# A change to a kernel

A Trainium2 kernel in Tile. Each change is traced through the code before it is run; then its result is given, and at the end why.

## The inputs

The reference program's inputs, by name, type and shape:

~~~text
x: float32 [4, 1024, 1024]
fside_BxSxS_0: float32 [4, 1024, 1024]
cond_512: float32 [4, 256]
L0_cond_w: float32 [1024]
L0_cond_u: float32 [1024]
L0_ffn_workspace: float32 [16, 1024]
L0_ffn_compete_w: float32 [16, 1024]
L0_ffn_compete_b: float32 [16]
L0_ffn_write_w: float32 [1024, 1024]
L0_ffn_write_b: float32 [1024]
L0_ffn_in_proj_w: float32 [3072, 1024]
L0_ffn_in_proj_b: float32 [3072]
L0_ffn_out_proj_w: float32 [1024, 1024]
L0_ffn_out_proj_b: float32 [1024]
L0_ffn_ig_w: float32 [1, 1024]
L0_ffn_ig_b: float32 [1]
L0_ffn_norm_pre_w: float32 [1024]
L0_ffn_norm_post_w: float32 [1024]
~~~

## The kernel

This version passes the check below. Parts that the changes do not touch are left out, as marked.

~~~python
import math
from contextlib import ExitStack
import concourse.bass as bass
import concourse.tile as tile
from concourse import mybir
from concourse.bass import ts
from concourse.masks import make_identity
from concourse._compat import with_exitstack
F32 = mybir.dt.float32
U32 = mybir.dt.uint32
AF = mybir.ActivationFunctionType
ALU = mybir.AluOpType
AX = mybir.AxisListType
PSUM = bass.MemoryType.PSUM
DRAM = bass.MemoryType.DRAM
P = 128
B, L, D = 4, 1024, 1024
S, K, NB = 16, 4, 2
H = 16
HD = D // H
NK = D // P
NT = L // P
NJ = H // 2
R = B * S
C = H * S
EPS = 1e-6
EXP_CLAMP = math.exp(30.0)
DEN_MIN = 1e-8
DEN_MAX = 3e38
GAP_MIN = 1e-9
EXP_LN_SET = 6
SCALE = 1.0 / math.sqrt(HD)
# ... lines 33 to 58 left out
):
    nc = tc.nc
    TD = cond.shape[1]
    dram = ctx.enter_context(tc.tile_pool(name="dram", bufs=1, space=DRAM))
    const = ctx.enter_context(tc.tile_pool(name="const", bufs=1))
    small = ctx.enter_context(tc.tile_pool(name="small", bufs=4))
    rows = [dram.tile([B * L, D], F32, name=f"rows{n}") for n in range(NB)]
    turned_rows = [dram.tile([NT, P, NK, P], F32, name=f"turned_rows{b}") for b in range(B)]
    pin = tc.keep_in_program_order
    def move(dst, src):
        pin(nc.sync.dma_start(dst, src))
    weights = ctx.enter_context(tc.tile_pool(name="weights", bufs=1))
    def wide(name):
        return weights.tile([P, 2, D], F32, tag="wide", bufs=9, name=name)
    def load_rows(w, n, name):
        wj = wide(name)
        move(wj, w[ts(n, 2 * P), :].rearrange("(j p) d -> p j d", p=P))
        return wj
    def load_kv(n, blk):
        j2, w = n // 2, (wk, wv)[n % 2]
        wj = wide(f"wkv{blk}_{n}")
        move(wj, w[ts(j2, 2)].rearrange("j p k c -> p j (k c)"))
        return wj.rearrange("p j (k c) -> p j k c", c=P)
    wo_next, ww_sb, wkv = [], [], []
    def load_ahead(blk, n):
        if blk == 0:
            if n < 4:
                wo_next.append(load_rows(wo, n, f"wp{n}"))
                return
            n -= 4
        if n < 4:
            ww_sb.append(load_rows(ww, n, f"ww{blk}_{n}"))
        else:
            wkv.append(load_kv(n - 4, blk))
    rc_stack = ExitStack()
    rc = rc_stack.enter_context(tc.tile_pool(name="rec_const", bufs=1))
    cond_sb = rc.tile([P, B, TD], F32, name="cond_sb")
    nc.sync.dma_start(cond_sb, cond.partition_broadcast(P))
    w_sb = rc.tile([P, NK], F32, name="w_sb")
    nc.sync.dma_start(w_sb, w_decay)
    ident = const.tile([P, P], F32, name="ident")
    make_identity(nc, ident)
    minus_half = const.tile([P, 1], F32, name="minus_half")
    nc.gpsimd.memset(minus_half, -0.5)
    logits = const.tile([P, L], F32, name="logits")
    nc.gpsimd.memset(logits, 0.0)
    first_row = const.tile([P, 1], F32, name="first_row")
    npost_bc = const.tile([P, D], F32, name="npost_bc")
    cb_col = const.tile([P, 1], F32, name="cb_col")
# ... lines 108 to 111 left out
    npre_sb = const.tile([P, NK], F32, name="npre_sb")
    nc.sync.dma_start(npre_sb, npre)
    cw_sb = const.tile([P, NK, S], F32, name="cw_sb")
# ... lines 115 to 118 left out
    bq_sb = const.tile([P, NJ], F32, name="bq_sb")
    nc.sync.dma_start(bq_sb, bq)
    kv_bias = const.tile([P, NJ, 2], F32, name="kv_bias")
# ... lines 122 to 124 left out
    def load_exp_ln():
        return nc.scalar.add_instruction(
            mybir.InstLoadActFuncSet(
                name=nc.get_next_instruction_name(),
                engine=mybir.EngineType.Activation,
                act_func_set_id=EXP_LN_SET,
            )
        )
    load_exp_ln()
    def inv_rms(total, parts, n, name):
        mean = small.tile([P, n], F32, tag=f"mean{n}", name=f"mean_{name}")
        nc.vector.tensor_scalar(mean[:parts], total, 1.0 / D, EPS, ALU.mult, ALU.add)
        r = small.tile([P, n], F32, tag=f"inv{n}", name=f"inv_{name}")
        nc.gpsimd.tensor_tensor(
            r[:parts], mean[:parts], minus_half[:parts].to_broadcast([parts, n]), ALU.pow
        )
        return r
    lhs = rc.tile([P, NK + 1, 2, S], F32, name="lhs")
# ... lines 143 to 145 left out
    spread = rc.tile([P, B, 2, S], F32, name="spread")
# ... lines 147 to 151 left out
    npost_col = const.tile([P, NK], F32, name="npost_col")
    bo_col = const.tile([P, NK], F32, name="bo_col")
    cw_pad = const.tile([P, NK, 2 * S], F32, name="cw_pad")
    nc.gpsimd.memset(cw_pad, 0.0)
    cw_next = cw_pad[:, :, :S]
    wo_cw = const.tile([P, NJ, S], F32, name="wo_cw")
    u_sb = rc.tile([P, NK], F32, name="u_sb")
    nc.sync.dma_start(u_sb, u)
    decay = rc.tile([P, B, NK], F32, name="decay")
    log_gap = rc.tile([P, B, NK], F32, name="log_gap")
    clamp_gap = rc.tile([P, B, NK], F32, name="clamp_gap")
    turn = rc.tile([P, B, NK], F32, name="turn")
    gain = rc.tile([P, B], F32, name="gain")
    half_log_gain = rc.tile([P, B], F32, name="half_log_gain")
    twice_root = rc.tile([P, B], F32, name="twice_root")
    plus_half = rc.tile([P, 1], F32, name="plus_half")
    minus_ident = rc.tile([P, P], F32, name="minus_ident")
    nc.scalar.activation(w_sb, w_sb, AF.Exp)
    nc.scalar.activation(w_sb, w_sb, AF.Exp, scale=-1.0)
    tf = rc.tile([P, B], F32, name="tf")
    nc.vector.tensor_reduce(tf, cond_sb, AX.X, ALU.add)
    nc.scalar.activation(tf, tf, AF.Exp, scale=-1.0)
    nc.vector.tensor_scalar_add(tf, tf, 1.0)
    nc.vector.reciprocal(tf, tf)
    half = rc.tile([P, B], F32, name="half")
# ... lines 177 to 187 left out
    gap = rc.tile([P, B * NK], F32, name="gap")
# ... lines 189 to 196 left out
    with tc.tile_pool(name="rec", bufs=1) as rec, tc.tile_pool(
        name="rec_ps", bufs=1, space=PSUM
    ) as rec_ps:
        columns = rec_ps.tile([P, 512], F32, name="columns")
# ... lines 201 to 203 left out
        raw = rec_ps.tile([P, L], F32, name="raw")
        def load(i):
            kf = rec.tile([P, L], F32, tag="kf", bufs=4, name=f"kf_{i}")
            move(kf, ft[i // NK, ts(i % NK, P), :])
            return kf
        HK = NK // 2
        gate = {}
        def load_gates(n):
            gate[n] = rec.tile([P, HK, L], F32, tag="gate", bufs=3, name=f"gate{n}")
            for k in range(HK):
                move(gate[n][:, k, :], xt[n // 2, ts(n % 2 * HK + k, P), :])
        def gates(n):
            pin(nc.scalar.activation(gate[n], gate[n], AF.Sigmoid))
            pin(load_exp_ln())
        def gate_of(i):
            return gate[i // HK][:, i % HK, :]
        def terms_exp(i, kf):
            b, k = i // NK, i % NK
            ek = rec.tile([P, L], F32, tag="ek", bufs=2, name=f"ek_{i}")
            pin(nc.scalar.activation(ek, kf, AF.Exp, bias=log_gap[:, b, k : k + 1]))
            return ek
        def terms(i, kf, ek):
            b, k = i // NK, i % NK
            pin(nc.gpsimd.tensor_scalar(ek, ek, clamp_gap[:, b, k : k + 1], 0.0, ALU.min, ALU.max))
            ekv = rec.tile([P, L], F32, tag="ekv", bufs=2, name=f"ekv_{i}")
            pin(nc.gpsimd.tensor_tensor(ekv, ek, kf, ALU.mult))
            return ekv
        def own_exp(i, kf):
            own = rec_ps.tile([P, L], F32, tag="own", bufs=1, name=f"own_{i}")
            pin(nc.scalar.activation(own, kf, AF.Exp, bias=u_sb[:, i % NK : i % NK + 1]))
            return own
        def scan(dst, src, i, start, back):
            dec = dec_ps[:, i // NK, i % NK : i % NK + 1].to_broadcast([P, dst.shape[1]])
            way = slice(None, None, -1) if back else slice(None)
            pin(
                nc.vector.tensor_tensor_scan(
                    dst[:, way], dec, src[:, way], start, ALU.mult, ALU.add
                )
            )
        def sums_a(i, ek, ekv):
            b, k = i // NK, i % NK
            both = rec.tile([P, 2, L], F32, tag="both", bufs=2, name=f"both_{i}")
            scan(both[:, 0, :], ek, i, 0.0, False)
            scan(both[:, 1, :], ekv, i, 0.0, False)
            edge = edge_ps[:, i % 8, :]
            pin(nc.vector.tensor_scalar_mul(edge, both[:, :, L - 1], turn[:, b, k : k + 1]))
            den = both[:, 0, :]
            scan(den, den, i, edge[:, 0:1], True)
            return both, edge
        def den_sum(both, own):
            den = both[:, 0, :]
            pin(nc.vector.scalar_tensor_tensor(den, own, EXP_CLAMP, den, ALU.min, ALU.add))
        def own_value(i, kf, own):
            ov = rec.tile([P, L], F32, tag="ov", bufs=1, name=f"ov_{i}")
            pin(nc.vector.scalar_tensor_tensor(ov, own, EXP_CLAMP, kf, ALU.min, ALU.mult))
            return ov
        def add_negated(num_ps, src, first, halves=(0, 1)):
            for h in halves:
                pin(
                    nc.tensor.matmul(
                        num_ps[:, ts(h, 512)],
                        minus_ident,
                        src[:, ts(h, 512)],
                        start=first,
                        stop=not first,
                    )
                )
        def floor(both):
            den = both[:, 0, :]
            pin(nc.gpsimd.tensor_scalar(den, den, DEN_MAX, DEN_MIN, ALU.min, ALU.max))
        def numerator(i, both, edge):
            num = both[:, 1, :]
            scan(num, num, i, edge[:, 1:2], True)
        def numerator_half(i, both, edge, h):
            num = both[:, 1, ts(h, 512)]
            scan(num, num, i, edge[:, 1:2] if h else both[:, 1, 512:513], True)
        def guess(i, both):
            quo = rec.tile([P, L], F32, tag="quo", bufs=2, name=f"quo_{i}")
            b = i // NK
            pin(nc.scalar.activation(quo, both[:, 0, :], AF.Ln))
            pin(
                nc.scalar.activation(
                    quo, quo, AF.Exp, scale=-1.0, bias=half_log_gain[:, b : b + 1]
                )
            )
            return quo
        def gated(i, both, quo):
            xk = gate_of(i)
            den = both[:, 0, :]
            pin(nc.gpsimd.tensor_tensor(den, den, quo, ALU.mult))
            pin(nc.gpsimd.tensor_tensor(xk, xk, quo, ALU.mult))
        every = slice(0, L)
        def newton(i, both, quo, num_ps, part=every):
            b = i // NK
            pin(
                nc.vector.scalar_tensor_tensor(
                    both[:, 0, part],
                    both[:, 0, part],
                    twice_root[:, b : b + 1],
                    num_ps[:, part],
                    ALU.subtract,
                    ALU.mult,
                )
            )
        def product(i, both, engine, part=every):
            xk = gate_of(i)[:, part]
            pin(engine.tensor_tensor(xk, xk, both[:, 0, part], ALU.mult))
        def square(i, quo, part=every):
            pin(nc.scalar.activation(quo[:, part], gate_of(i)[:, part], AF.Square))
        def contract(i, src, w, halves=(0, 1)):
            b, k = i // NK, i % NK
            rows_b = slice(32 * b, 32 * b + 32)
            for h in halves:
                pin(
                    nc.tensor.matmul(
                        raw[rows_b, ts(h, 512)],
                        lhs[:, w].rearrange("p h s -> p (h s)"),
                        src[:, ts(h, 512)],
                        start=(k == 0 and w == k),
                        stop=(k == NK - 1 and w == NK),
                    )
                )
        def turn_half(i, stage, h):
            xk = gate_of(i)
            ptr = rec_ps.tile([P, 4, P], F32, tag="ptr", bufs=1, name=f"ptr_{i}_{h}")
            for q in range(4):
                pin(nc.tensor.transpose(ptr[:, q, :], xk[:, ts(4 * h + q, P)], ident))
            pin(nc.scalar.copy(stage[:, 4 * h : 4 * h + 4, :], ptr))
        def staged(i):
            return rec.tile([P, NT, P], F32, tag="stage", bufs=1, name=f"stage_{i}")
        def send(i, stage):
            b, k = i // NK, i % NK
            pin(
                nc.scalar.dma_start(
                    rows[0][ts(b, L), ts(k, P)].rearrange("(t p) c -> p t c", p=P), stage
                )
            )
        def store_turned(i):
            b, k = i // NK, i % NK
            move(
                turned_rows[b][:, :, k, :].rearrange("t p c -> p t c"),
                gate_of(i).rearrange("p (t c) -> p t c", c=P),
            )
        def store(i):
            stage = staged(i)
            for h in range(2):
                turn_half(i, stage, h)
            send(i, stage)
        N = B * NK
        kf, ek, ekv, both, edge, own, quo, num_ps = {}, {}, {}, {}, {}, {}, {}, {}
# ... lines 354 to 358 left out
        ek[0] = terms_exp(0, kf[0])
        ek[1] = terms_exp(1, kf[1])
        ekv[0] = terms(0, kf[0], ek[0])
        for i in range(N):
# ... lines 363 to 377 left out
            if older:
                contract(i - 2, quo[i - 2], NK)
                store(i - 2)
            if past:
                gated(i - 1, both[i - 1], quo[i - 1])
            if i + 1 < N:
                ekv[i + 1] = terms(i + 1, kf[i + 1], ek[i + 1])
            den_sum(both[i], own[i])
            floor(both[i])
            if past:
                newton(i - 1, both[i - 1], quo[i - 1], num_ps[i - 1])
                product(i - 1, both[i - 1], nc.gpsimd)
                store_turned(i - 1)
            ov = own_value(i, kf[i], own[i])
            num_ps[i] = rec_ps.tile([P, L], F32, tag="num", bufs=1, name=f"num_{i}")
            add_negated(num_ps[i], ov, True)
            if i < N - 1:
                numerator(i, both[i], edge[i])
            else:
                for h in (1, 0):
                    numerator_half(i, both[i], edge[i], h)
            quo[i] = guess(i, both[i])
            if i + 2 < N:
                ek[i + 2] = terms_exp(i + 2, kf[i + 2])
            if past:
                square(i - 1, quo[i - 1])
                contract(i - 1, gate_of(i - 1), (i - 1) % NK)
            if i < N - 1:
                add_negated(num_ps[i], both[i][:, 1, :], False)
        i = N - 1
        gated(i, both[i], quo[i])
        for h in (1, 0):
            add_negated(num_ps[i], both[i][:, 1, :], False, (h,))
        contract(i - 1, quo[i - 1], NK)
        store(i - 1)
        for h in (1, 0):
            newton(i, both[i], quo[i], num_ps[i], ts(h, 512))
        for h in (1, 0):
            product(i, both[i], nc.vector, ts(h, 512))
            square(i, quo[i], ts(h, 512))
        store_turned(i)
        for h in (1, 0):
            contract(i, gate_of(i), NK - 1, (h,))
            contract(i, quo[i], NK, (h,))
        nc.gpsimd.tensor_tensor(
            cw_next, cw_sb, npost_col.unsqueeze(2).to_broadcast([P, NK, S]), ALU.mult
        )
        raw_sb = rec.tile([P, L], F32, tag="ek", bufs=2, name="raw_sb")
        sq = rec_ps.tile([P, L], F32, tag="own", bufs=1, name="sq")
        mean = rec.tile([P, L], F32, tag="ekv", bufs=2, name="mean_sq")
        root = rec.tile([P, L], F32, tag="ek", bufs=2, name="root")
        eps_col = rc.tile([P, 1], F32, name="eps_col")
        nc.gpsimd.memset(eps_col, EPS)
        spread_cols = spread.rearrange("p b h s -> p (b h s)")
        for h in (1, 0):
            part = ts(h, 512)
            pin(nc.vector.tensor_copy(raw_sb[:, part], raw[:, part]))
            pin(nc.tensor.matmul(sq[:, part], spread_cols, raw_sb[:, part], start=True, stop=True))
            if h == 1:
                stage = staged(i)
                turn_half(i, stage, 0)
        for h in (1, 0):
            part = ts(h, 512)
            pin(
                nc.scalar.activation(root[:, part], sq[:, part], AF.Ln, scale=1.0 / D, bias=eps_col)
            )
            pin(nc.scalar.activation(root[:, part], root[:, part], AF.Exp, scale=-0.5))
            pin(
                nc.vector.tensor_scalar(
                    mean[:, part], sq[:, part], -0.5 / D, -0.5 * EPS, ALU.mult, ALU.add
                )
            )
        turn_half(i, stage, 1)
        send(i, stage)
        for h in (1, 0):
            part = ts(h, 512)
            pin(nc.vector.tensor_tensor(mean[:, part], mean[:, part], root[:, part], ALU.mult))
            pin(nc.vector.tensor_tensor(mean[:, part], mean[:, part], root[:, part], ALU.mult))
            pin(
                nc.vector.scalar_tensor_tensor(
                    root[:, part], mean[:, part], 1.5, root[:, part], ALU.add, ALU.mult
                )
            )
            pin(nc.vector.tensor_tensor(logits[:, part], root[:, part], raw_sb[:, part], ALU.mult))
    rc_stack.close()
    keep = ctx.enter_context(tc.tile_pool(name="keep", bufs=1))
    slots = keep.tile([R, D], F32, name="slots")
    score_bias = keep.tile([P, B, C + S], F32, name="score_bias")
    nc.gpsimd.memset(score_bias[:, :, C:], 0.0)
    bias_rows = keep.tile([P, D], F32, name="bias_rows")
    nc.gpsimd.memset(bias_rows, 0.0)
    stack = keep.tile([P, S], F32, name="stack")
    nc.vector.tensor_reduce(
        stack, ident.rearrange("p (q e) -> p e q", q=4)[:, :S, :], AX.X, ALU.add
    )
    work = ctx.enter_context(tc.tile_pool(name="work", bufs=1))
    wps = ctx.enter_context(tc.tile_pool(name="work_ps", bufs=1, space=PSUM))
    def row(name, parts=P):
        return work.tile([parts, D], F32, tag="row", bufs=5, name=name)
    def trow(name, parts=P):
        return work.tile([parts, D], F32, tag="trow", bufs=3, name=name)
    def fat(name):
        return work.tile([P, D], F32, tag="fat", bufs=2, name=name)
    def half_row(name):
        return work.tile([P, 2 * C + S], F32, tag="half", bufs=2, name=name)[:, : D // 2]
    def bank(tag, name, bufs=2):
        return wps.tile([P, 512], F32, tag=tag, bufs=bufs, name=name)
    def turned(name):
        return wps.tile([P, 4, P], F32, tag="tr", bufs=2, name=name)
    def turn_output_weights(wot, groups):
        for n in groups:
            jb, h = n // 2, n % 2
            pt = turned(f"pwt{jb}_{h}")
            for q in range(4):
                pin(
                    nc.tensor.transpose(
                        pt[:, q, :], wo_next[jb // 2][:, jb % 2, ts(4 * h + q, P)], ident
                    )
                )
            pin(nc.scalar.copy(wot[:, 4 * h : 4 * h + 4, ts(jb, P)], pt))
    def project(wot, sums, n):
        acc = bank("psc", f"acc{n}")
        for o in (0, 2, 4, 6, 1, 3, 5, 7):
            pin(
                nc.tensor.matmul(
                    acc[ts(o // 2, 2 * S), :],
                    cw_pad[:, o, :],
                    wot[:, o, ts(n, 512)],
                    start=(o % 2 == 0),
                    stop=(o % 2 == 1),
                )
            )
        pin(nc.scalar.copy(sums[:, ts(n, 512)], acc))
    def finish_projection(sums):
        pc = bank("aux", "pc", 1)
        for jb in range(NJ):
            pin(
                nc.tensor.matmul(
                    pc[:, ts(jb, S)], sums[:, ts(jb, P)], stack, start=True, stop=True
                )
            )
        pin(nc.scalar.copy(wo_cw.rearrange("p j s -> p (j s)"), pc[:, :P]))
    def write_slots(blk, begin_loads, begin):
        def small_tile(shape, name, dtype=F32):
            return small.tile(shape, dtype, tag=name, bufs=1, name=f"{name}{blk}")
        first, last = blk == 0, blk == NB - 1
        wb_bc = row(f"wb_bc{blk}", R)
        move(wb_bc, wb.partition_broadcast(R))
        if first:
            wot = work.tile([P, B, NK, C + S], F32, tag="km", name="wot")
            wot = wot.rearrange("p b k c -> p (b k c)")[:, : NK * D]
            wot = wot.rearrange("p (o f) -> p o f", f=D)
            sums = fat("sums")
            turn_output_weights(wot, range(8))
        if first:
            pin(nc.vector.tensor_scalar_add(logits, logits, cb_col))
        best = small_tile([P, 8], "best")
        pin(nc.vector.max(best, logits))
        where = small_tile([P, 8], "where", U32)
        pin(nc.vector.max_index(where, best, logits))
        at = small_tile([P, K], "at", U32)
        pin(nc.vector.tensor_scalar_add(at, where[:, :K], first_row))
        neg = small_tile([P, 1], "neg")
        pin(nc.vector.tensor_scalar_mul(neg, best[:, 0:1], -1.0))
        wgt = small_tile([P, K], "wgt")
        den = small_tile([P, 1], "wgt_den")
        pin(nc.scalar.activation(wgt, best[:, :K], AF.Exp, bias=neg, accum_out=den))
        pin(nc.vector.reciprocal(den, den))
        pin(nc.vector.tensor_scalar_mul(wgt, wgt, den))
        got = []
        for k in range(K):
            got.append((trow if k < 3 else row)(f"got{blk}_{k}"))
            nc.gpsimd.indirect_dma_start(
                out=got[k],
                out_offset=None,
                in_=rows[blk][:],
                in_offset=bass.IndirectOffsetOnAxis(ap=at[:, k : k + 1], axis=0),
            )
        if first:
            project(wot, sums, 0)
            turn_output_weights(wot, range(8, 16))
            project(wot, sums, 1)
            pb = bank("aux", "pboc", 1)
            for k in range(NK):
                pin(
                    nc.tensor.matmul(
                        pb[:, :S],
                        bo_col[:, k : k + 1].to_broadcast([P, P]),
                        cw_next[:, k],
                        start=(k == 0),
                        stop=(k == NK - 1),
                    )
                )
            bo_cw = small_tile([P, S], "bo_cw")
            nc.gpsimd.memset(bo_cw, 0.0)
            pin(nc.scalar.copy(bo_cw[:S, :], pb[:S, :S]))
            for n in range(1, 5):
                wkv.append(load_kv(n, blk))
        pin(nc.vector.tensor_add(slots, slots, wb_bc))
        mix = row(f"mix{blk}")
        for k in range(K):
            if k == 0:
                pin(nc.vector.tensor_scalar_mul(mix, got[k], wgt[:, 0:1]))
            else:
                pin(
                    nc.vector.scalar_tensor_tensor(
                        mix, got[k], wgt[:, k : k + 1], mix, ALU.mult, ALU.add
                    )
                )
# ... lines 587 to 617 left out
        for h in range(2):
# ... lines 619 to 624 left out
            pin(
                nc.vector.tensor_tensor(
                    slots_t[:, part],
                    pt.rearrange("p (k r) -> p k r", r=R),
                    npost_col[:, part].unsqueeze(2).to_broadcast([P, 4, R]),
                    ALU.mult,
                )
            )
        junk = row(f"junk{blk}", R)
        total = small_tile([R, 1], "slot_total")
        pin(nc.scalar.activation(junk, slots, AF.Square, accum_out=total))
        if first:
            finish_projection(sums)
        mean = small_tile([R, 1], "slot_mean")
        pin(nc.vector.tensor_scalar(mean, total, 1.0 / D, EPS, ALU.mult, ALU.add))
        inv = small_tile([R, 1], "slot_inv")
        pin(nc.gpsimd.tensor_tensor(inv, mean, minus_half[:R], ALU.pow))
        inv_kv = small_tile([P, 1], "inv_kv")
        pin(nc.vector.tensor_scalar_mul(inv_kv[:R], inv, SCALE))
        pin(nc.vector.tensor_copy(inv_kv[R:], inv))
        pkv = [bank("psc", f"pkv{blk}_{g}") for g in range(2)]
        kv = row(f"kv{blk}")
        diag = [
            fat(f"diag{blk}_{v}").rearrange("p (j b h s) -> p j b h s", b=B, h=2, s=S)
            for v in range(2)
        ]
# ... lines 651 to 664 left out
        def kv_copy(g):
            dst = kv[:, ts(g, 512)]
            if g == 0:
                pin(nc.vector.tensor_scalar_mul(dst, pkv[g], inv_kv))
            else:
                pin(nc.scalar.mul(dst, pkv[g], inv_kv))
# ... lines 671 to 704 left out
        km = work.tile([P, B, NK, C + S], F32, tag="km", name=f"km{blk}")
# ... lines 706 to 709 left out
        for g in range(2):
# ... lines 711 to 743 left out
            pin(
                nc.vector.tensor_copy(
                    score_bias[:, :, ts(g, P)].rearrange("p b (j c) -> p b j c", c=2 * S),
                    pb.rearrange("p (j b c) -> p b j c", b=B, c=2 * S),
                )
            )
        begin(km)
        if not last:
            pin(
                nc.vector.scalar_tensor_tensor(
                    slots, slots, inv, npost_bc[:R, :], ALU.mult, ALU.mult
                )
            )
        vm = [work.tile([P, 2, D], F32, tag=f"vm{b}", name=f"vm{blk}_{b}") for b in range(B)]
        vmc = work.tile([P, B, 2, S], F32, tag="vmc", name=f"vmc{blk}")
        for b in range(B):
            for c in range(2):
                for h in range(2):
                    pm = bank("po", f"pv{blk}_{b}_{c}_{h}")
                    for q in range(4):
                        j = 4 * c + q
                        pin(
                            nc.tensor.matmul(
                                pm[ts(q, 2 * S), :],
                                values[:, j, ts(b, 2 * S)],
# ... lines 769 to 801 left out
    def attention(blk):
        last = blk == NB - 1
        N = B * NT
        junk = logits if last else fat(f"junk{blk}")
        y, xin, xt_g, psc, two, inv, lgs = {}, {}, {}, {}, {}, {}, {}
        lg_ps, maps = {}, {}
        def load(g):
            r = slice(g * P, (g + 1) * P)
            y[g] = row(f"y{blk}_{g}")
            move(y[g], rows[blk][r, :])
            if not last:
                xt_g[g] = trow(f"xt{g}").rearrange("p (k c) -> p k c", c=P)
                move(xt_g[g], turned_rows[g // NT][g % NT])
        def turn_rows(g):
            xt_g[g] = trow(f"xt{blk}_{g}").rearrange("p (k c) -> p k c", c=P)
            for h in range(2):
                ptr = turned(f"ptr{g}_{h}")
                for q in range(4):
                    pin(nc.tensor.transpose(ptr[:, q, :], y[g][:, ts(4 * h + q, P)], ident))
                dst = xt_g[g][:, 4 * h : 4 * h + 4, :]
                pin(nc.vector.tensor_copy(dst, ptr) if h == 0 else nc.scalar.copy(dst, ptr))
        def scores(g):
            n = C if last else C + S
            psc[g] = bank("psc", f"psc{blk}_{g}")
            for k in range(NK):
                pin(
                    nc.tensor.matmul(
                        psc[g][:, :n],
                        xt_g[g][:, k, :],
                        maps["km"][:, g // NT, k, :n],
                        start=(k == 0),
                        stop=(k == NK - 1),
                    )
                )
        def softmax(g):
            n = f"{blk}_{g}"
            two[g] = work.tile([P, 2 * C + S], F32, tag="half", bufs=2, name=f"e{n}")
            e = two[g][:, :C]
            w = C if last else C + S
            pin(nc.vector.tensor_add(two[g][:, :w], psc[g][:, :w], score_bias[:, g // NT, :w]))
            e3 = e.rearrange("p (h s) -> p h s", s=S)
            mx = small.tile([P, H], F32, tag="mx", name=f"mx{n}")
            pin(nc.vector.tensor_reduce(mx, e3, AX.X, ALU.max))
            pin(
                nc.vector.tensor_tensor(
                    e3, e3, mx.unsqueeze(2).to_broadcast([P, H, S]), ALU.subtract
                )
            )
            pin(nc.scalar.activation(e, e, AF.Exp))
        def softmax_sum(g):
            n = f"{blk}_{g}"
            e = two[g][:, :C]
            e3 = e.rearrange("p (h s) -> p h s", s=S)
            den = small.tile([P, H], F32, tag="den", name=f"den{n}")
            pin(nc.vector.tensor_reduce(den, e3, AX.X, ALU.add))
            pin(nc.vector.reciprocal(den, den))
            pin(
                nc.gpsimd.tensor_tensor(
                    e3, e3, den.unsqueeze(2).to_broadcast([P, H, S]), ALU.mult
                )
            )
        def turn_weights(g):
            if last:
                pet = bank(("aux", "lg")[g % 2], f"pet{blk}_{g}", 1)[:, :C]
            else:
                pet = turned(f"pet{blk}_{g}").rearrange("p q c -> p (q c)")[:, :C]
            pet = pet.rearrange("p (q c) -> p q c", c=P)
            for h in range(2):
                pin(nc.tensor.transpose(pet[:, h, :], two[g][:, ts(h, P)], ident))
            pin(nc.scalar.copy(two[g][:, C + S :].rearrange("p (h t) -> p h t", h=2), pet))
        def output(g):
            b = g // NT
            vm = maps["vm"][b]
            et = two[g][:, C + S :]
            for h in range(2):
                po = bank("po", f"po{blk}_{g}_{h}")
                for c in range(2):
                    pin(
                        nc.tensor.matmul(
                            po,
                            et[:, ts(c, P)],
                            vm[:, c, ts(h, 512)],
                            start=(c == 0),
                            stop=(c == 1),
                        )
                    )
                half = y[g][:, ts(h, 512)]
                pin(nc.vector.tensor_add(half, po, half))
            if last:
                return
            pc = bank("aux", f"poc{g}", 1)[:, :S]
            for c in range(2):
                pin(
                    nc.tensor.matmul(
                        pc,
                        et[:, ts(c, P)],
                        maps["vmc"][:, b, c, :],
                        start=(c == 0),
                        stop=(c == 1),
                    )
                )
            lgs[g] = small.tile([P, S], F32, tag="lgs", name=f"lgs{g}")
            pin(nc.vector.tensor_add(lgs[g], pc, two[g][:, C : C + S]))
        def square_sum(src, name):
            total = small.tile([P, 1], F32, tag="total", name=f"total_{name}")
            pin(nc.scalar.activation(junk, src, AF.Square, accum_out=total))
            return total
        def inverse_root(total, name):
            mean = small.tile([P, 1], F32, tag="mean", name=f"mean_{name}")
            pin(nc.vector.tensor_scalar(mean, total, 1.0 / D, EPS, ALU.mult, ALU.add))
            r = small.tile([P, 1], F32, tag="inv", bufs=6, name=f"inv{name}")
            pin(nc.gpsimd.tensor_tensor(r, mean, minus_half, ALU.pow))
            return r
        def norm(g, total):
            inv[g] = inverse_root(total, f"{blk}_{g}")
            pin(nc.vector.scalar_tensor_tensor(y[g], y[g], inv[g], npost_bc, ALU.mult, ALU.mult))
            if not last:
                move(rows[blk + 1][g * P : (g + 1) * P, :], y[g])
        def next_logits(g, r):
            pin(
                nc.vector.scalar_tensor_tensor(
                    lgs[g], lgs[g], inv[g], r.to_broadcast([P, S]), ALU.mult, ALU.mult
                )
            )
        def turn_logits(g):
            b, t = g // NT, g % NT
            part = slice(32 * b, 32 * b + S)
            if t % 4 == 0:
                lg_ps[b, t // 4] = bank("lg", f"lg{g}", 1)
            lg = lg_ps[b, t // 4]
            pin(nc.tensor.transpose(lg[:S, ts(t % 4, P)], lgs[g], ident))
            if t % 4 == 3:
                pin(
                    nc.scalar.activation(
                        logits[part, ts(t // 4, 512)], lg[:S, :], AF.Identity, bias=cb_col[:S]
                    )
                )
        def begin_loads():
            for g in range(3):
                load(g)
        def begin(km):
            maps["km"] = km
            if last:
                turn_rows(0)
            scores(0)
            softmax(0)
            softmax_sum(0)
            if last:
                turn_rows(1)
        def run(vm, vmc):
            maps["vm"], maps["vmc"] = vm, vmc
            turn_weights(0)
            for g in range(N + 1):
                here, next_, past = g < N, g + 1 < N, g > 0
                if g + 3 < N:
                    load(g + 3)
                if here and last:
                    xin[g] = fat(f"xin{g}")
                    move(xin[g], x[g // NT, ts(g % NT, P), :])
                if not last and 4 <= g < 4 + 2 * 9 and g % 2 == 0:
                    load_ahead(blk + 1, (g - 4) // 2)
                if past and not last:
                    total_n = square_sum(y[g - 1], f"n{g - 1}")
                if next_:
                    scores(g + 1)
                    softmax(g + 1)
                if past and not last:
                    inv_n = inverse_root(total_n, f"n{g - 1}")
                if next_:
                    softmax_sum(g + 1)
                if past and last:
                    pin(nc.gpsimd.tensor_add(y[g - 1], y[g - 1], xin[g - 1]))
                    move(out[(g - 1) // NT, ts((g - 1) % NT, P), :], y[g - 1])
                if next_ and past and not last:
                    next_logits(g - 1, inv_n)
                if here:
                    output(g)
                if past and not last:
                    if not next_:
                        next_logits(g - 1, inv_n)
                    turn_logits(g - 1)
                if last and g + 2 < N:
                    turn_rows(g + 2)
                if next_:
                    turn_weights(g + 1)
                if here:
                    total = square_sum(y[g], f"{blk}_{g}")
                    norm(g, total)
        return begin_loads, begin, run
    for b in range(B):
        move(slots[ts(b, S), :], space)
    for blk in range(NB):
        begin_loads, begin, run = attention(blk)
        run(*write_slots(blk, begin_loads, begin))
def kernel(**inputs):
# ... lines 997 to 1030 left out
    for name, v in laid.items():
        v = _np.ascontiguousarray(v)
        arrays[f"in_{name}_dram"] = v
        args.append(
            nc.dram_tensor(
# ... lines 1036 to 1038 left out
    args.append(nc.dram_tensor("out_0_dram", (B, L, D), _mybir.dt.float32, kind="ExternalOutput").ap())
# ... lines 1040 to 1044 left out
~~~

## The check

Each version is built for the chip and then run in the instruction-level simulator with its race detector on. The run must end, and the outputs must be finite and agree with the reference within bounds. A version can fail by a data race, a semaphore race, a deadlock, NaN or inf, wrong values, a read of memory that it has not written, or a refusal by the build. The simulator fills memory that was never written with NaN and refuses most reads of bytes that still belong to an earlier tile. Tile gives a tile its slot at its first write; tiles of one tag take their slots in the order in which the code first writes them, while other ready work may be reordered; a deadlock over slots is found when the kernel is built. The race detector takes semaphore waits and drains, with what follows from them, as order. Queue order serves between TensorE's matmuls and transposes, except in the row-tile case below; on another engine it does not order a compute instruction's write after an earlier compute instruction's read, whatever the distance. It also counts as data races, when nothing orders them, two engines on one PSUM bank and 32-partition quadrant, reads included; two matmuls from different row tiles of one tiling mode into one bank and quadrant; and two Pool instructions in which different Q7 cores both read or both write the same 16 partitions, the cores being counted from each operand's start partition. A wait on an engine's compute instruction covers its earlier compute instructions. Most reads of SBUF or PSUM bytes last written under another tensor's name are refused, padding included.

## Change 1, to the kernel above

~~~diff
--- before.py
+++ after.py
@@ -277,27 +277,32 @@
         def numerator_half(i, both, edge, h):
             num = both[:, 1, ts(h, 512)]
             scan(num, num, i, edge[:, 1:2] if h else both[:, 1, 512:513], True)
-        def guess(i, both):
+        every = slice(0, L)
+        def guess(i, both, parts=(every,)):
             quo = rec.tile([P, L], F32, tag="quo", bufs=2, name=f"quo_{i}")
             b = i // NK
-            pin(nc.scalar.activation(quo, both[:, 0, :], AF.Ln))
-            pin(
-                nc.scalar.activation(
-                    quo, quo, AF.Exp, scale=-1.0, bias=half_log_gain[:, b : b + 1]
-                )
-            )
+            for part in parts:
+                pin(nc.scalar.activation(quo[:, part], both[:, 0, part], AF.Ln))
+                pin(
+                    nc.scalar.activation(
+                        quo[:, part],
+                        quo[:, part],
+                        AF.Exp,
+                        scale=-1.0,
+                        bias=half_log_gain[:, b : b + 1],
+                    )
+                )
             return quo
-        def gated(i, both, quo):
-            xk = gate_of(i)
-            den = both[:, 0, :]
-            pin(nc.gpsimd.tensor_tensor(den, den, quo, ALU.mult))
-            pin(nc.gpsimd.tensor_tensor(xk, xk, quo, ALU.mult))
-        every = slice(0, L)
-        def newton(i, both, quo, num_ps, part=every):
+        def gated(i, both, quo, part=every):
+            xk = gate_of(i)[:, part]
+            den = both[:, 0, part]
+            pin(nc.gpsimd.tensor_tensor(den, den, quo[:, part], ALU.mult))
+            pin(nc.gpsimd.tensor_tensor(xk, xk, quo[:, part], ALU.mult))
+        def newton(i, both, quo, num_ps, part=every, out=None):
             b = i // NK
             pin(
                 nc.vector.scalar_tensor_tensor(
-                    both[:, 0, part],
+                    both[:, 0, part] if out is None else out[:, part],
                     both[:, 0, part],
                     twice_root[:, b : b + 1],
                     num_ps[:, part],
@@ -305,9 +310,9 @@
                     ALU.mult,
                 )
             )
-        def product(i, both, engine, part=every):
+        def product(i, factor, engine, part=every):
             xk = gate_of(i)[:, part]
-            pin(engine.tensor_tensor(xk, xk, both[:, 0, part], ALU.mult))
+            pin(engine.tensor_tensor(xk, xk, factor[:, part], ALU.mult))
         def square(i, quo, part=every):
             pin(nc.scalar.activation(quo[:, part], gate_of(i)[:, part], AF.Square))
         def contract(i, src, w, halves=(0, 1)):
@@ -386,79 +391,87 @@
             floor(both[i])
             if past:
                 newton(i - 1, both[i - 1], quo[i - 1], num_ps[i - 1])
-                product(i - 1, both[i - 1], nc.gpsimd)
+                product(i - 1, both[i - 1][:, 0, :], nc.gpsimd)
                 store_turned(i - 1)
             ov = own_value(i, kf[i], own[i])
             num_ps[i] = rec_ps.tile([P, L], F32, tag="num", bufs=1, name=f"num_{i}")
             add_negated(num_ps[i], ov, True)
-            if i < N - 1:
-                numerator(i, both[i], edge[i])
-            else:
-                for h in (1, 0):
-                    numerator_half(i, both[i], edge[i], h)
+            if i == N - 1:
+                break
+            numerator(i, both[i], edge[i])
             quo[i] = guess(i, both[i])
             if i + 2 < N:
                 ek[i + 2] = terms_exp(i + 2, kf[i + 2])
             if past:
                 square(i - 1, quo[i - 1])
                 contract(i - 1, gate_of(i - 1), (i - 1) % NK)
-            if i < N - 1:
-                add_negated(num_ps[i], both[i][:, 1, :], False)
+            add_negated(num_ps[i], both[i][:, 1, :], False)
         i = N - 1
-        gated(i, both[i], quo[i])
-        for h in (1, 0):
-            add_negated(num_ps[i], both[i][:, 1, :], False, (h,))
-        contract(i - 1, quo[i - 1], NK)
-        store(i - 1)
-        for h in (1, 0):
-            newton(i, both[i], quo[i], num_ps[i], ts(h, 512))
-        for h in (1, 0):
-            product(i, both[i], nc.vector, ts(h, 512))
-            square(i, quo[i], ts(h, 512))
-        store_turned(i)
-        for h in (1, 0):
-            contract(i, gate_of(i), NK - 1, (h,))
-            contract(i, quo[i], NK, (h,))
+        halves = [(h, ts(h, 512)) for h in (1, 0)]
+        raw_sb = rec.tile([P, L], F32, tag="ov", bufs=1, name="raw_sb")
+        sq = rec_ps.tile([P, L], F32, tag="own", bufs=1, name="sq")
+        eps_col = rc.tile([P, 1], F32, name="eps_col")
+        nc.gpsimd.memset(eps_col, EPS)
+        spread_cols = spread.rearrange("p b h s -> p (b h s)")
         nc.gpsimd.tensor_tensor(
             cw_next, cw_sb, npost_col.unsqueeze(2).to_broadcast([P, NK, S]), ALU.mult
         )
-        raw_sb = rec.tile([P, L], F32, tag="ek", bufs=2, name="raw_sb")
-        sq = rec_ps.tile([P, L], F32, tag="own", bufs=1, name="sq")
-        mean = rec.tile([P, L], F32, tag="ekv", bufs=2, name="mean_sq")
-        root = rec.tile([P, L], F32, tag="ek", bufs=2, name="root")
-        eps_col = rc.tile([P, 1], F32, name="eps_col")
-        nc.gpsimd.memset(eps_col, EPS)
-        spread_cols = spread.rearrange("p b h s -> p (b h s)")
-        for h in (1, 0):
-            part = ts(h, 512)
+        quo[i] = guess(i, both[i], [part for _, part in halves])
+        square(i - 1, quo[i - 1])
+        for h, part in halves:
+            numerator_half(i, both[i], edge[i], h)
+            gated(i, both[i], quo[i], part)
+            add_negated(num_ps[i], both[i][:, 1, :], False, (h,))
+        for h, part in halves:
+            newton(i, both[i], quo[i], num_ps[i], part, num_ps[i])
+            product(i, num_ps[i], nc.vector, part)
+            square(i, quo[i], part)
+        def spread_squares(h, part):
             pin(nc.vector.tensor_copy(raw_sb[:, part], raw[:, part]))
             pin(nc.tensor.matmul(sq[:, part], spread_cols, raw_sb[:, part], start=True, stop=True))
-            if h == 1:
-                stage = staged(i)
-                turn_half(i, stage, 0)
-        for h in (1, 0):
-            part = ts(h, 512)
+        for h, part in halves:
+            contract(i - 1, gate_of(i - 1), NK - 2, (h,))
+            if h == 0:
+                spread_squares(*halves[0])
+            contract(i - 1, quo[i - 1], NK, (h,))
+            contract(i, gate_of(i), NK - 1, (h,))
+            contract(i, quo[i], NK, (h,))
+        store_turned(i)
+        root = rec.tile([P, L], F32, tag="quo", bufs=2, name="root")
+        square_root = rec.tile([P, L], F32, tag="ekv", bufs=2, name="square_root")
+        def norm_root(part):
             pin(
                 nc.scalar.activation(root[:, part], sq[:, part], AF.Ln, scale=1.0 / D, bias=eps_col)
             )
             pin(nc.scalar.activation(root[:, part], root[:, part], AF.Exp, scale=-0.5))
-            pin(
-                nc.vector.tensor_scalar(
-                    mean[:, part], sq[:, part], -0.5 / D, -0.5 * EPS, ALU.mult, ALU.add
-                )
-            )
-        turn_half(i, stage, 1)
-        send(i, stage)
-        for h in (1, 0):
-            part = ts(h, 512)
-            pin(nc.vector.tensor_tensor(mean[:, part], mean[:, part], root[:, part], ALU.mult))
-            pin(nc.vector.tensor_tensor(mean[:, part], mean[:, part], root[:, part], ALU.mult))
+            pin(nc.scalar.activation(square_root[:, part], root[:, part], AF.Square))
+        def norm_logits(part):
+            t = square_root[:, part]
+            pin(nc.vector.scalar_tensor_tensor(t, sq[:, part], EPS * D, t, ALU.add, ALU.mult))
             pin(
                 nc.vector.scalar_tensor_tensor(
-                    root[:, part], mean[:, part], 1.5, root[:, part], ALU.add, ALU.mult
-                )
-            )
-            pin(nc.vector.tensor_tensor(logits[:, part], root[:, part], raw_sb[:, part], ALU.mult))
+                    t, t, -3.0 * D, root[:, part], ALU.add, ALU.mult
+                )
+            )
+            pin(
+                nc.vector.scalar_tensor_tensor(
+                    t, t, -0.5 / D, raw[:, part], ALU.mult, ALU.mult
+                )
+            )
+            pin(nc.vector.tensor_scalar_add(logits[:, part], t, cb_col))
+        norm_root(halves[0][1])
+        spread_squares(*halves[1])
+        norm_logits(halves[0][1])
+        norm_root(halves[1][1])
+        norm_logits(halves[1][1])
+        turn = rec_ps.tile([P, NT, P], F32, tag="num", bufs=1, name="turn")
+        for t in range(NT):
+            pin(nc.tensor.transpose(turn[:, t, :], gate_of(i - 1)[:, ts(t, P)], ident))
+        stage = staged(i - 1)
+        for h in range(2):
+            pin(nc.scalar.copy(stage[:, 4 * h : 4 * h + 4, :], turn[:, 4 * h : 4 * h + 4, :]))
+        send(i - 1, stage)
+        store(i)
     rc_stack.close()
     keep = ctx.enter_context(tc.tile_pool(name="keep", bufs=1))
     slots = keep.tile([R, D], F32, name="slots")
@@ -472,6 +485,9 @@
     )
     work = ctx.enter_context(tc.tile_pool(name="work", bufs=1))
     wps = ctx.enter_context(tc.tile_pool(name="work_ps", bufs=1, space=PSUM))
+    wot = work.tile([P, B, NK, C + S], F32, tag="km", name="wot")
+    wot = wot.rearrange("p b k c -> p (b k c)")[:, : NK * D]
+    wot = wot.rearrange("p (o f) -> p o f", f=D)
     def row(name, parts=P):
         return work.tile([parts, D], F32, tag="row", bufs=5, name=name)
     def trow(name, parts=P):
@@ -524,13 +540,8 @@
         wb_bc = row(f"wb_bc{blk}", R)
         move(wb_bc, wb.partition_broadcast(R))
         if first:
-            wot = work.tile([P, B, NK, C + S], F32, tag="km", name="wot")
-            wot = wot.rearrange("p b k c -> p (b k c)")[:, : NK * D]
-            wot = wot.rearrange("p (o f) -> p o f", f=D)
-            sums = fat("sums")
+            sums = work.tile([P, 2, D], F32, tag=f"vm{B - 1}", name="sums")[:, 0, :]
             turn_output_weights(wot, range(8))
-        if first:
-            pin(nc.vector.tensor_scalar_add(logits, logits, cb_col))
         best = small_tile([P, 8], "best")
         pin(nc.vector.max(best, logits))
         where = small_tile([P, 8], "where", U32)
@@ -557,20 +568,6 @@
             project(wot, sums, 0)
             turn_output_weights(wot, range(8, 16))
             project(wot, sums, 1)
-            pb = bank("aux", "pboc", 1)
-            for k in range(NK):
-                pin(
-                    nc.tensor.matmul(
-                        pb[:, :S],
-                        bo_col[:, k : k + 1].to_broadcast([P, P]),
-                        cw_next[:, k],
-                        start=(k == 0),
-                        stop=(k == NK - 1),
-                    )
-                )
-            bo_cw = small_tile([P, S], "bo_cw")
-            nc.gpsimd.memset(bo_cw, 0.0)
-            pin(nc.scalar.copy(bo_cw[:S, :], pb[:S, :S]))
             for n in range(1, 5):
                 wkv.append(load_kv(n, blk))
         pin(nc.vector.tensor_add(slots, slots, wb_bc))
@@ -633,8 +630,6 @@
         junk = row(f"junk{blk}", R)
         total = small_tile([R, 1], "slot_total")
         pin(nc.scalar.activation(junk, slots, AF.Square, accum_out=total))
-        if first:
-            finish_projection(sums)
         mean = small_tile([R, 1], "slot_mean")
         pin(nc.vector.tensor_scalar(mean, total, 1.0 / D, EPS, ALU.mult, ALU.add))
         inv = small_tile([R, 1], "slot_inv")
@@ -754,10 +749,27 @@
                     slots, slots, inv, npost_bc[:R, :], ALU.mult, ALU.mult
                 )
             )
-        vm = [work.tile([P, 2, D], F32, tag=f"vm{b}", name=f"vm{blk}_{b}") for b in range(B)]
+        vm = []
         vmc = work.tile([P, B, 2, S], F32, tag="vmc", name=f"vmc{blk}")
         for b in range(B):
+            vm.append(work.tile([P, 2, D], F32, tag=f"vm{b}", name=f"vm{blk}_{b}"))
             for c in range(2):
+                if first and b == 0 and c == 1:
+                    finish_projection(sums)
+                    pb = bank("aux", "pboc", 1)
+                    for k in range(NK):
+                        pin(
+                            nc.tensor.matmul(
+                                pb[:, :S],
+                                bo_col[:, k : k + 1].to_broadcast([P, P]),
+                                cw_next[:, k],
+                                start=(k == 0),
+                                stop=(k == NK - 1),
+                            )
+                        )
+                    bo_cw = small_tile([P, S], "bo_cw")
+                    nc.gpsimd.memset(bo_cw, 0.0)
+                    pin(nc.scalar.copy(bo_cw[:S, :], pb[:S, :S]))
                 for h in range(2):
                     pm = bank("po", f"pv{blk}_{b}_{c}_{h}")
                     for q in range(4):
@@ -813,13 +825,15 @@
                 xt_g[g] = trow(f"xt{g}").rearrange("p (k c) -> p k c", c=P)
                 move(xt_g[g], turned_rows[g // NT][g % NT])
         def turn_rows(g):
+            ptr = [turned(f"ptr{g}_{h}") for h in range(2)]
+            for h in range(2):
+                for q in range(4):
+                    pin(nc.tensor.transpose(ptr[h][:, q, :], y[g][:, ts(4 * h + q, P)], ident))
             xt_g[g] = trow(f"xt{blk}_{g}").rearrange("p (k c) -> p k c", c=P)
-            for h in range(2):
-                ptr = turned(f"ptr{g}_{h}")
-                for q in range(4):
-                    pin(nc.tensor.transpose(ptr[:, q, :], y[g][:, ts(4 * h + q, P)], ident))
-                dst = xt_g[g][:, 4 * h : 4 * h + 4, :]
-                pin(nc.vector.tensor_copy(dst, ptr) if h == 0 else nc.scalar.copy(dst, ptr))
+            return [
+                lambda h=h: pin(nc.scalar.copy(xt_g[g][:, 4 * h : 4 * h + 4, :], ptr[h]))
+                for h in range(2)
+            ]
         def scores(g):
             n = C if last else C + S
             psc[g] = bank("psc", f"psc{blk}_{g}")
@@ -912,11 +926,34 @@
             r = small.tile([P, 1], F32, tag="inv", bufs=6, name=f"inv{name}")
             pin(nc.gpsimd.tensor_tensor(r, mean, minus_half, ALU.pow))
             return r
-        def norm(g, total):
-            inv[g] = inverse_root(total, f"{blk}_{g}")
+        def norm(g):
+            inv[g] = inverse_root(square_sum(y[g], f"{blk}_{g}"), f"{blk}_{g}")
             pin(nc.vector.scalar_tensor_tensor(y[g], y[g], inv[g], npost_bc, ALU.mult, ALU.mult))
             if not last:
                 move(rows[blk + 1][g * P : (g + 1) * P, :], y[g])
+        def norm_last(g):
+            total = square_sum(y[g], f"{blk}_{g}")
+            z = row(f"z{blk}")
+            for h in range(2):
+                part = ts(h, 512)
+                pin(nc.vector.tensor_tensor(z[:, part], y[g][:, part], npost_bc[:, part], ALU.mult))
+            inv[g] = inverse_root(total, f"{blk}_{g}")
+            if last:
+                for h in range(2):
+                    part = ts(h, 512)
+                    pin(
+                        nc.vector.scalar_tensor_tensor(
+                            y[g][:, part], z[:, part], inv[g], xin[g][:, part], ALU.mult, ALU.add
+                        )
+                    )
+                    move(out[g // NT, ts(g % NT, P), part], y[g][:, part])
+                return
+            total = square_sum(z, f"n{g}")
+            pin(nc.scalar.mul(y[g], z, inv[g]))
+            move(rows[blk + 1][g * P : (g + 1) * P, :], y[g])
+            for _ in range(2):
+                pin(nc.vector.tensor_tensor(total, total, inv[g], ALU.mult))
+            next_logits(g, inverse_root(total, f"n{g}"))
         def next_logits(g, r):
             pin(
                 nc.vector.scalar_tensor_tensor(
@@ -942,12 +979,16 @@
         def begin(km):
             maps["km"] = km
             if last:
-                turn_rows(0)
+                for copy in turn_rows(0):
+                    copy()
             scores(0)
+            if last:
+                copies = turn_rows(1)
+                copies[0]()
             softmax(0)
+            if last:
+                copies[1]()
             softmax_sum(0)
-            if last:
-                turn_rows(1)
         def run(vm, vmc):
             maps["vm"], maps["vmc"] = vm, vmc
             turn_weights(0)
@@ -960,16 +1001,22 @@
                     move(xin[g], x[g // NT, ts(g % NT, P), :])
                 if not last and 4 <= g < 4 + 2 * 9 and g % 2 == 0:
                     load_ahead(blk + 1, (g - 4) // 2)
-                if past and not last:
+                if past and here and not last:
                     total_n = square_sum(y[g - 1], f"n{g - 1}")
                 if next_:
                     scores(g + 1)
+                    turn = last and g + 2 < N
+                    if turn:
+                        copies = turn_rows(g + 2)
+                        copies[0]()
                     softmax(g + 1)
-                if past and not last:
+                    if turn:
+                        copies[1]()
+                if past and here and not last:
                     inv_n = inverse_root(total_n, f"n{g - 1}")
                 if next_:
                     softmax_sum(g + 1)
-                if past and last:
+                if past and here and last:
                     pin(nc.gpsimd.tensor_add(y[g - 1], y[g - 1], xin[g - 1]))
                     move(out[(g - 1) // NT, ts((g - 1) % NT, P), :], y[g - 1])
                 if next_ and past and not last:
@@ -977,16 +1024,13 @@
                 if here:
                     output(g)
                 if past and not last:
-                    if not next_:
+                    if here and not next_:
                         next_logits(g - 1, inv_n)
                     turn_logits(g - 1)
-                if last and g + 2 < N:
-                    turn_rows(g + 2)
                 if next_:
                     turn_weights(g + 1)
                 if here:
-                    total = square_sum(y[g], f"{blk}_{g}")
-                    norm(g, total)
+                    (norm if next_ else norm_last)(g)
         return begin_loads, begin, run
     for b in range(B):
         move(slots[ts(b, S), :], space)
~~~

### Trace

1. Hunks in order.
- `guess`, `gated` take parts; `newton` gains `out`; `product` takes a factor.
- The loop breaks at i = 31 after `add_negated(..., True)`.
- Epilogue: `raw_sb` moves to tag `ov` (bufs 1), `root` to `quo` (bufs 2), `square_root` to `ekv`; `newton` writes PSUM `num_ps`; new PSUM tile `turn`, tag `num`; `cb_col` is added in `norm_logits`.
- `wot` is allocated at outer scope; `sums` moves to tag `vm3`; `finish_projection` and `bo_cw` move into the `vm` loop.
- `turn_rows` returns deferred ScalarE copies; new `norm_last` with row `z`; conditions in `run` change.

2. Is work lost at the break? Trip 31 skips `square(30)` and `contract(30, gate, 6)`. The epilogue holds `square(i - 1, quo[i - 1])` and `contract(i - 1, gate_of(i - 1), NK - 2, (h,))`; 30 % 8 = 6 = NK − 2. `store(30)` is replaced by the `turn` block, and `store(i)` follows. Per half on partitions 96..127, k = 6 adds twice, then k = 7, with stop at `w == NK`. The start came at i = 24. The halves are separate banks, so the groups are whole.

3. Does rebinding `turn` break `sums_a`? `sums_a` reads `turn[:, b, k : k + 1]` of the enclosing function, and every call lies in the loop, before `turn = rec_ps.tile(...)`. Inside `run`, `turn = last and g + 2 < N` is local. The old value is what gets read.

4. Order of halves. `numerator_half(h=1)` starts from `edge[:, 1:2]`; h = 0 starts from `both[:, 1, 512:513]`, written by h = 1. `gated` touches only plane 0 and the gate, and `add_negated` only reads plane 1, so that seed survives. The `num_ps` start matmuls came in trip 31 on both banks; the second matmul per bank accumulates before `newton` overwrites.

5. Is the new `newton` legal? Output PSUM fp32, in0 SBUF, scalar `twice_root` SBUF, in1 PSUM: one PSUM tensor input. The Trainium skill, "PSUM — Partial Sum Buffer", allows VectorE one tensor input from PSUM and 4-byte writes. `product(i, num_ps[i], nc.vector, part)` has one PSUM input; the GpSimd call keeps `both[i - 1][:, 0, :]` in SBUF. In `norm_logits`, `sq` and `raw` appear in different instructions, and `cb_col` is a pointer scalar. All legal.

6. Tags of `rec`. `raw_sb` waits on `ov_31`, last read by `add_negated` in trip 31. `quo_31` needs the slot of `quo_29`, last read by `contract(i - 2, ...)` early in trip 31. `root` is first written in `norm_root`, after all four contracts of both halves in program order, so `quo_30` is released. `sq` waits on `own_31`, last read by `own_value`. `turn` waits on `num_31`, last read by `product`; it is 8 × 128 × 4 = 4096 bytes, equal to `[P, L]`, so PSUM does not grow. Each transpose writes 512 bytes within one bank. The stage copies read one bank each after their transposes. No cycle forms.

7. Bank sharing. `spread_squares(1)` reads `raw[:, 512:]` on VectorE while TensorE writes `raw[:, :512]`: other bank. `sq` half 1 is read by ScalarE `Ln`, then by VectorE in `norm_logits`, which also reads `square_root`, written by ScalarE after that `Ln`; that wait orders the pair. The same holds for half 0.

8. Arithmetic. With r = root and m = sq/D + EPS, old: r(1.5 − 0.5 m r²)·raw + cb. New: t = (sq + EPS·D) r² = D m r²; (t − 3D) r; times −0.5/D gives r(1.5 − 0.5 m r²), times `raw`, plus `cb_col`. Equal. The removed add in `write_slots` is thereby covered; block 1 gets `cb_col` in `turn_logits`.

9. `sums` under `vm3`. `work` has bufs 1, so `vm0_3` waits until `sums` is released. Its last reader, `finish_projection`, is issued at b = 0, c = 1, long before b = 3. Only plane 0 is written and read. `wo_cw` and `bo_cw` are now written after (b = 0, c = 0) but before (b = 0, c = 1). Their readers lie in lines 769 to 801, left out; whether a `vmc` product sits inside c = 0 cannot be seen. No printed line reads either tile earlier. The `aux` bank passes `pc` to `pboc` after the copy into `wo_cw`, and to `poc0` later.

10. `turn_rows`. Both `tr` slots are taken at once (bufs 2); in the last block `pet` uses `aux`/`lg`, so nothing else holds `tr`. At g = 0: `turn_rows(2)` needs the slots freed by the copies of `turn_rows(1)` in `begin`, and `y[2]` from `begin_loads`. At g = 29: `turn_rows(31)` reads `y[31]`, loaded at g = 28. `trow` holds `xt[g+1]`, `xt[g+2]` of 3 slots. `scores(g + 2)` comes one trip after both copies.

11. Row slots for `z`. At g = 31 loads have ended; live rows are `y[30]` and `y[31]` at most, so `z` fits in 5. In block 0, `y[30]` is released after `square_sum(y[30])` at g = 31 and its store.

12. `norm_last`, block 0. z = y·npost; stored y = z·inv, as before. The second total is sum(z²)·inv², equal to the old sum over the normed row. `next_logits(31)` runs at g = 31; `turn_logits(31)` at g = 32, where `here` is false and nothing else fires. At g = 31 `next_logits(30, inv_n)` fires under `here and not next_`, before `turn_logits(30)`. `nc.scalar.mul(y[g], z, inv[g])` overwrites `y` after VectorE's reads; it depends on `z` and Tile tracks the write after read. Tags: `total` (bufs 4) and `inv` (bufs 6) have at most three live tiles.

13. `norm_last`, block 1. y = z·inv + `xin[31]`, loaded at g = 31; two stores cover disjoint halves of `out`. Rows 0..30 are stored under `past and here and last` at g = 1..31. `fat` holds `xin[30]`, `xin[31]`; `junk` is `logits` here. Every row is written once.

14. Weighing. Slots, banks, operands and arithmetic close on printed lines, and no pool grows. The riskiest new access is the in-place PSUM write `newton(..., num_ps[i])` followed by reuse of the slot as `turn`; it is closed by `add_negated(..., False, (h,))` preceding it and `product` being the last reader. What stays open is the unseen reader of `wo_cw` and `bo_cw` in step 9, which would fail if it came first. On the printed lines the version should pass.

Verdict before the run: it passes the check (chance of passing: 72 in 100).

### Result

The version passed the check.

## Why change 1 passed

A near version deadlocked:

~~~text
DeadlockException: Deadlock detected!
Tile diag0_1_2169 (needed by I-2171, InstMemset from kernel.py::647) is waiting for a slot of tag 'fat' of pool 'work' (bufs=2); all of that tag's slots are held by diag0_0_2168, sums_1942.
Tile pk0_4_0_2309 (needed by I-2310, InstMatmult from kernel.py::713) is waiting for a slot of tag 'psc' of pool 'work_ps' (bufs=2); all of that tag's slots are held by pk0_0_0_2276, pk0_2_0_2288.
Tile xt3_2577 (needed by I-2578, InstDMACopy from kernel.py::69) is waiting for a slot of tag 'trow' of pool 'work' (bufs=3); all of that tag's slots are held by xt0_2255, xt1_2259, xt2_2263.
[cut]
~~~

From that version to this one:

~~~diff
--- before.py
+++ after.py
@@ -541,5 +541,5 @@
         move(wb_bc, wb.partition_broadcast(R))
         if first:
-            sums = fat("sums")
+            sums = work.tile([P, 2, D], F32, tag=f"vm{B - 1}", name="sums")[:, 0, :]
             turn_output_weights(wot, range(8))
         best = small_tile([P, 8], "best")
@@ -750,7 +750,8 @@
                 )
             )
-        vm = [work.tile([P, 2, D], F32, tag=f"vm{b}", name=f"vm{blk}_{b}") for b in range(B)]
+        vm = []
         vmc = work.tile([P, B, 2, S], F32, tag="vmc", name=f"vmc{blk}")
         for b in range(B):
+            vm.append(work.tile([P, 2, D], F32, tag=f"vm{b}", name=f"vm{blk}_{b}"))
             for c in range(2):
                 if first and b == 0 and c == 1:
~~~

The weakest place is the lifetime of `sums`. The change moves `finish_projection(sums)`, its last reader, from before the `diag` allocation into the `vm` loop under `if first and b == 0 and c == 1`. The rule: a tag has `bufs` slots, and a tile holds its slot until its last access, read or write, finishes.

In the near version `sums = fat("sums")` held one of the two `fat` slots, while `diag` needs both (`for v in range(2)`). The message shows it: `diag0_1_2169` waits for tag 'fat', held by `diag0_0_2168` and `sums_1942`. `sums` is freed only by `finish_projection`, pinned on TensorE behind matmuls that likely need `diag0_1` (left-out lines). The 'psc' and 'trow' waits likely follow from that. In the earlier kernel `fat("sums")` was safe because `finish_projection(sums)` came before `diag`.

The closing line is `sums = work.tile([P, 2, D], F32, tag=f"vm{B - 1}", name="sums")[:, 0, :]`. Tag `vm3` is next written at b = 3, after `finish_projection` at b = 0, c = 1, so the slot is released first. Both tiles are `[P, 2, D]`, so the tag does not grow. Whether the `vm.append` hunk is needed: not run. The deadlock is found at build and gives no program.

On a chip. No chip run of this version is shown, and a pass in the simulator leaves that open.

The trace in hindsight. Step 9 decided it: `sums` under `vm3` is released at b = 0, c = 1, before `vm0_3`. It missed that this tag avoids the `fat` conflict with `diag`, and step 14 ranked `newton` riskiest instead.

Step 14's "no pool grows" stands on recount: `bo_cw` only moves, and `sums`, `z`, `raw_sb`, `root`, `square_root` and `turn` take existing tags at their existing sizes.

Step 9 rested on left-out lines for the readers of `wo_cw` and `bo_cw`; the pass settles that doubt for the simulator. Step 6's releases early in trip 31 also rest partly on left-out lines.

To carry over. When a change moves a tile's last reader later, list the tiles of the same tag first written before that reader and count them against `bufs`. Where the tile's tag also changes, work out what conflict the old tag would have had.
